# A change to a kernel

A Trainium2 kernel in raw Bass for eight cores. Each change is traced through the code before it is run; then its result is given, and at the end why.

## The inputs

The reference program's inputs, by name, type and shape, before any split over the cores:

~~~text
L0_attn_a_x: float32 [4, 512, 256]
L0_attn_a_qkv_w: float32 [16, 48]
L0_attn_a_conv_w0: float32 [8, 1, 3, 3]
L0_attn_a_conv_b0: float32 [8]
L0_attn_a_conv_w1: float32 [8, 1, 3, 3]
L0_attn_a_conv_b1: float32 [8]
L0_attn_a_proj_w: float32 [16, 16]
L0_attn_a_proj_b: float32 [16]
L0_attn_a_ln_w: float32 [16]
L0_attn_a_ln_b: float32 [16]
L0_attn_b_w_qkv: float32 [768, 256]
L0_attn_b_b_qkv: float32 [768]
L0_ffn_gate_W_packed: int32 [2048, 128]
L0_ffn_gate_scales: float32 [2048, 8]
L0_ffn_up_W_packed: int32 [2048, 128]
L0_ffn_up_scales: float32 [2048, 8]
L0_ffn_down_W_packed: int32 [256, 1024]
L0_ffn_down_scales: float32 [256, 64]
~~~

## The kernel

This version passes the check below. Parts that the changes do not touch are left out, as marked.

~~~python
from contextlib import ExitStack
import numpy as np
import concourse.bass as bass
from concourse import mybir
P = 128
CORES = 8
PAIR = 2
ROWS, D = 512, 256
RT = ROWS // P
OWN = ROWS // PAIR
QT = OWN // P
GRP = 32
OGRP = GRP // PAIR
KT = D // P
CH = 16
HCH = CH // 2
WIN = 8
HALVES = D // (WIN * CH)
WG = RT * HALVES
BLK = WIN * HCH
F = 2048
NCH = F // P
QB = 32
# ... lines 24 to 32 stand in the diff
I_EXP = -8
WB_EXP = 6
MAX_EXP = 8
MQK, MKQ = 2 * P, P // PAIR
C_ID = 0
# ... lines 38 to 53 left out
READY = {piece: n + 1 for n, piece in enumerate(PIECES)}
# ... lines 55 to 57 left out
constants_set clock_words_set blocks_ready second_blocks_ready conv_bias_ready conv_bias_projected conv_bias_taken
raw_scales_in scale_max_ready scale_max_turned scale_max_spread scale_max_all scale_max_taken
var_ready rstd_ready xn_ready xt_ready xt_evacuated xt_lo_ready
# ... lines 61 to 67 stand in the diff
b_weights_f32_in wb_hi_ready wb_lo_ready
b_qk_projected b_rope_sum b_rope_ready b_hi_ready b_lo_ready b_max_row_in
# ... lines 70 to 76 stand in the diff
""".split() + [f"scales_in{n}" for n in range(len(PIECES))]
def program(nc, x, x_rows, a_qkv_blocks, a_shifted_blocks, a_proj_blocks, a_taps, a_conv_bias, a_proj_w, a_rows,
            b_qkv_t, b_bias_t, bv_row, ring_rows, head_picks, gate_words, gate_scale_t, up_words,
            up_scale_t, down_words, down_scale_t, consts, scratch, spill, out):
    f32, f16, bf16, i32 = mybir.dt.float32, mybir.dt.float16, mybir.dt.bfloat16, mybir.dt.int32
# ... lines 82 to 84 left out
    AX = mybir.AxisListType
    ctx = ExitStack()
    with ctx:
        def sb(name, shape, dt=f32):
            return ctx.enter_context(nc.sbuf_tensor(name, shape, dt))
# ... lines 90 to 95 left out
        ident = con[:, C_ID:C_ID + P]
        cos_t = con[:, C_COS:C_COS + ROWS]
        sin_t = con[:, C_SIN:C_SIN + ROWS]
# ... lines 99 to 102 left out
        shifted = sb("shifted", [P, 3, WIN, HCH])
        bdp = sb("bdp", [P, WIN, CH])
# ... lines 105 to 111 stand in the diff
        pb_, lw, lb = (a_row[:, n, :] for n in range(3))
        wb_hi = sb("wb_hi", [P, KT, 5, NH * HD], f16)
        wb_lo = sb("wb_lo", [P, KT, 5, NH * HD], f16)
        bqk = sb("bqk", [P, 2, 2, 2])
        picks = sb("picks", [P, PICKED, 2, 2, 4 * HD], f16)
        bv = sb("bv", [P, NH, HD])
        w_hi = [sb(f"w_hi{m}", [P, 2 * F], f16) for m in range(3)]
        w_lo = [sb(f"w_lo{m}", [P, 2 * F], f16) for m in range(3)]
# ... lines 120 to 133 left out
        X, xn = (row_memory[:, n * RT * D:(n + 1) * RT * D].rearrange("p (j d) -> p j d", j=RT) for n in range(2))
# ... lines 135 to 146 left out
        def part(shape, dt=f32):
            n = int(np.prod(shape[1:]))
            size = n * mybir.dt.size(dt) // 4
# ... lines 150 to 161 left out
        def bank(i, n=1):
            return banks[:, i:i + n, :].rearrange("p a b -> p (a b)")
        def chain(eng, sem):
            count = [0]
            def link(ins):
                count[0] += 1
                ins.then_inc(sem, 1)
                eng.wait_ge(sem, count[0])
# ... lines 170 to 181 left out
        def ln_apply(dve, src, tiles, n=0):
            dve.wait_ge(s["rstd_ready"], n + 1)
            for j in tiles:
                nc.vector.tensor_scalar(xn[:, j, :], src[:, j, :], mv[:, j, 0:1], rstd[:, j:j + 1],
                                        ALU.subtract, ALU.mult).then_inc(s["xn_ready"], 1)
        def keep_clock(o, count):
            for _ in range(count):
                nc.tensor.matmul(o, w_hi[0][:, F - P:F], w_hi[0][:, F - ROWS:F], start=True, stop=True)
        def turned_bank(n, kt):
            return bank((6, 4)[n] + kt)
        def transpose_rows(pe, columns, wait_products, parts):
            keep_clock(bank(0), wait_products)
            for n, tiles in enumerate(parts):
# ... lines 195 to 199 left out
                keep_clock(bank(0), 1)
# ... lines 201 to 204 left out
        a_veps = sb("a_veps", [P, RT])
        a_rstd = sb("a_rstd", [P, RT])
# ... lines 207 to 213 stand in the diff
        raw_scales = score[0][:].rearrange("p a b c -> p (a b c)")[:, 0:3 * P].rearrange("p (m n) -> p m n", m=3)
        mag = [sb(f"mag{n}", [P, 2, PIECE], f16) for n in range(2)]
# ... lines 216 to 218 left out
        gl = [part([P, ROWS]) for _ in range(2)]
        inter = [part([P, ROWS]) for _ in range(R)]
# ... lines 221 to 227 left out
        att, att2, tok = (flat[:, n * RT * D:(n + 1) * RT * D] for n in range(3))
# ... lines 229 to 241 left out
        brt = part([P, HALVES, ROWS])
# ... lines 243 to 293 left out
        def weight_lo(dve, n):
            dve.wait_ge(s["weight_hi_ready"], n + 1)
            nc.vector.tensor_tensor(piece_of(w_lo, n), values_of(n), piece_of(w_hi, n), ALU.subtract
# ... lines 297 to 303 stand in the diff
            for n in HALVED[stage]:
                dve.wait_ge(s["a_product"], WG * stage + 2 * n + 2)
                lower, upper = (prod[stage % 2][:, x * HCH // 2:(x + 1) * HCH // 2, 2 * n:2 * n + 2].rearrange(
                    "p c g b -> p c (g b)") for x in range(2))
                nc.vector.tensor_tensor(lower, lower, upper, ALU.add).then_inc(s["a_halved"], 1)
        def products(dve, stage, groups=range(WG)):
            br = stage % 2
            for g in groups:
# ... lines 312 to 319 left out
                if stage < 2:
                    q, k = by_channel(br, g)
                    a = q.unsqueeze(3).broadcast_to([P, HCH, WIN, WIN])
                    b = k.unsqueeze(2).broadcast_to([P, HCH, WIN, WIN])
                else:
                    a = score[br][:, g].rearrange("p i j -> p j i").unsqueeze(3).broadcast_to([P, WIN, WIN, HCH])
# ... lines 326 to 331 stand in the diff
            for j in range(n * QT, (n + 1) * QT):
                nc.vector.tensor_tensor(X[:, j], X[:, j], a_back[:, j], ALU.add).then_inc(s["x_taken"], 1)
        def prepare():
            with nc.Block() as block:
                @block.sync
                def _(sp):
# ... lines 338 to 345 left out
                    for j in range(RT):
                        sp.dma_start(X[:, j], x[0, j * P:(j + 1) * P]).then_inc(s[f"a_x_in{j}"], 16)
# ... lines 348 to 367 left out
                    sp.dma_start(X, x_rows.rearrange("(j p) w -> p j w", p=P)).then_inc(s["x_rows_in"], 16)
                    t4 = tok.rearrange("p (j c w) -> p j c w", j=RT, c=CH)
                    back = scratch.rearrange("c (q w) -> c q w", w=D)
                    for j in range(QT):
                        dst = scratch[:, j * P * CH:(j + 1) * P * CH].rearrange("c (p w) -> p c w", w=CH)
                        sp.wait_ge(s["a_tok_ready"], j + 1)
                        sp.dma_start(dst, t4[:, j]).then_inc(s[f"a_stored{j // QT}"], 16)
                    for o in range(PAIR):
                        sp.wait_ge(s[f"a_stored{o}"], 16 * QT)
                        for t in range(QT):
                            sp.dma_start(a_back[:, QT * o + t],
                                         back[t * CH // QT:(t + 1) * CH // QT, o * OGRP:(o + 1) * OGRP]
# ... lines 380 to 383 left out
                @block.gpsimd
                def _(pool):
# ... lines 386 to 392 stand in the diff
                        nc.gpsimd.tensor_tensor(a_rstd[:, here], a_veps[:, here], half_neg[:, here], ALU.pow
                                                ).then_inc(s["a_rstd_ready"], 1)
# ... lines 395 to 397 left out
                    nc.gpsimd.tensor_tensor(xt3, xt3, lb.unsqueeze(1).broadcast_to([P, RT * CH, CH]), ALU.add
                                            ).then_inc(s["a_xn_biased"], 1)
                @block.scalar
                def _(act):
# ... lines 402 to 412 left out
                    for kt in range(KT):
                        nc.scalar.copy(xta[:, kt, :], bank(6 + kt)).then_inc(s["a_xt_out"], 1)
# ... lines 415 to 434 left out
                    for br in range(2):
                        act.wait_ge(s["a_score_shifted"], br + 1)
                        nc.scalar.activation(score[br][:], score[br][:], ACT.Exp, scale=scale_a
                                             ).then_inc(s["a_exp_ready"], 1)
                    for br in range(2):
                        act.wait_ge(s["a_summed"], 4 * (3 + br))
                        nc.scalar.copy(window_view(xbr[br], br), bank(2 + br).rearrange(
                            "p (g i c) -> p g i c", g=WG, c=HCH)).then_inc(s["a_branch_ready"], 1)
# ... lines 443 to 448 stand in the diff
                        h = slice(m * RT * D // 2, (m + 1) * RT * D // 2)
                        nc.scalar.activation(att2[:, h], bank(2 + m), ACT.Square).then_inc(s["a_sq_ready"], 1)
                    t4 = tok.rearrange("p (j c w) -> p j c w", j=RT, c=CH)
                    for j in range(QT, RT):
                        act.wait_ge(s["a_tok_ready"], j + 1)
                        act.dma_start(scratch[:, j * P * CH:(j + 1) * P * CH].rearrange("c (p w) -> p c w", w=CH), t4[:, j]
                                      ).then_inc(s[f"a_stored{j // QT}"], 16)
# ... lines 456 to 458 left out
                def _(pe):
# ... lines 460 to 481 left out
                    for a in range(WIN):
                        ins = nc.tensor.matmul(bank(4 + a // 2)[:, a % 2 * 3 * BLK:(a % 2 + 1) * 3 * BLK],
# ... lines 484 to 490 stand in the diff
                        to = range(max(a - 1, 0), min(a + 2, WIN))
                        taps = w2[:, (to[0] - a + 4) * BLK:(to[-1] - a + 5) * BLK]
                        ins = nc.tensor.matmul(bank(2)[:, to[0] * BLK:(to[-1] + 1) * BLK], rows[:, a, :], taps,
                                               start=False, stop=a == WIN - 1, skip_group_check=True)
# ... lines 495 to 517 left out
                    for stage in range(4):
                        sums(stage)
                        if stage == 0:
# ... lines 521 to 527 left out
                            nc.tensor.transpose(bank(4)[0:3, 0:P], smax[:], ident).then_inc(s["scale_max_turned"], 1)
# ... lines 529 to 532 left out
                        if stage == 3:
                            pe.wait_ge(s["conv_bias_taken"], 1)
                            pe.wait_ge(s["scale_max_taken"], 1)
                            pe.wait_ge(s["a_branch_ready"], 1)
                            for g in range(WG):
                                j, h = divmod(g, HALVES)
                                ins = nc.tensor.transpose(bank(4 + h)[0:BLK, j * P:(j + 1) * P],
                                                          xbr[0][:, g].rearrange("p a b -> p (a b)"), ident)
                            ins.then_inc(s["a_branch_t_ready"], 1)
                    pe.wait_ge(s["a_branch_ready"], 2)
                    for a in range(WIN):
                        ins = nc.tensor.matmul(bank(6, 2)[BLK:, a * P:(a + 1) * P],
# ... lines 545 to 558 stand in the diff
                                o = bank(first, 2)[:, (j * HALVES + h) * P:(j * HALVES + h + 1) * P]
                                ins = nc.tensor.matmul(o, brt[:, h, j * P:(j + 1) * P],
                                                       weights[:].rearrange("p a b -> p (a b)"), start=False,
                                                       stop=j % 2 == 1 and h == HALVES - 1, skip_group_check=True)
# ... lines 563 to 565 left out
                def _(dve):
                    link = chain(dve, s["dve_chain"])
                    nc.vector.memset(w_hi[0][:, F - ROWS:F], 0.0).then_inc(s["clock_words_set"], 1)
# ... lines 569 to 582 left out
                    for j in range(RT):
                        if j % QT == 0:
                            dve.wait_ge(s["a_rstd_ready"], j // QT + 1)
# ... lines 586 to 606 left out
                    def take_projected():
                        dve.wait_ge(s["conv_bias_projected"], 1)
                        nc.vector.tensor_tensor(pb_, pb_, bank(5)[:, 0:CH], ALU.add).then_inc(s["conv_bias_taken"], 1)
# ... lines 610 to 612 left out
                    def centre_projection():
                        dve.wait_ge(s["conv_bias_taken"], 1)
                        for rows, w, mean in ((bdp[:], WIN, centre[:]),
                                              (pb_.unsqueeze(1), 1, centre[:, 0:1])):
                            n = rows.shape[0]
                            link(nc.vector.tensor_reduce(mean, rows, AX.X, ALU.add))
                            link(nc.vector.tensor_scalar(mean, mean, -1.0 / CH, None, ALU.mult))
# ... lines 620 to 629 stand in the diff
                                                     ALU.bitwise_and))
                        link(nc.vector.reciprocal(rpow2[:], pow2[:]))
                        link(nc.vector.tensor_scalar(rpow2[:], rpow2[:], 2.0 ** (W_EXP + 14), None, ALU.mult))
                    def softmax(br):
                        s64 = score[br][:].rearrange("p g i j -> p (g i) j")
# ... lines 635 to 637 left out
                        nc.vector.tensor_tensor(s64, S, smx[br][:].unsqueeze(2).broadcast_to([P, WG * WIN, WIN]),
                                                ALU.subtract).then_inc(s["a_score_shifted"], 1)
                    def probabilities(br):
                        s64 = score[br][:].rearrange("p g i j -> p (g i) j")
                        r = rsum[br][:].rearrange("p g i -> p (g i)")
                        dve.wait_ge(s["a_exp_ready"], br + 1)
                        link(nc.vector.tensor_reduce(r, s64, AX.X, ALU.add))
                        link(nc.vector.reciprocal(r, r))
                        nc.vector.tensor_tensor(s64, s64, r.unsqueeze(2).broadcast_to([P, WG * WIN, WIN]), ALU.mult
                                                ).then_inc(s["a_prob_ready"], 1)
                        dve.wait_ge(s["a_prob_ready"], br + 1)
# ... lines 649 to 672 left out
                    link(nc.vector.tensor_tensor(c_dn[:], pow2[:, 0:1], pow2[:, 1:2], ALU.mult))
                    link(nc.vector.tensor_scalar(c_dn[:], c_dn[:], pow2[:, 2:3], 2.0 ** -(W_EXP + I_EXP),
                                                 ALU.mult, ALU.mult))
                    dve.wait_ge(s["attn_b_weights_in"], 16 * 3)
                    link(nc.vector.tensor_scalar(bqk[:], bqk[:], 2.0 ** (X_EXP + WB_EXP), None, ALU.mult))
                    TH = RT * CH // 2
                    full = [P, TH, CH]
# ... lines 680 to 691 stand in the diff
                        h = slice(m * TH, (m + 1) * TH)
                        dve.wait_ge(s["a_sq_ready"], m + 1)
# ... lines 694 to 711 stand in the diff
                                att.rearrange("p (j w c) -> p j w c", j=RT, c=CH)[:, j],
                                xna[:, j, :].rearrange("p (w c) -> p w c", c=CH), ALU.add
# ... lines 714 to 726 left out
        def feed_forward(last):
# ... lines 728 to 735 left out
            with nc.Block() as block:
                @block.sync
                def _(sp):
# ... lines 739 to 748 left out
                def _(pool):
# ... lines 750 to 752 left out
                def _(act):
                    nc.scalar.activation(asked[:], half_neg[:, 0:1], ACT.Gelu_apprx_tanh
                                         ).then_inc(s["gelu_table_asked"], 1)
                    for n, these in enumerate(parts):
                        act.wait_ge(s["xt_ready"], n + 1)
                        cols = slice(these[0] * P, (these[-1] + 1) * P)
                        for kt in range(KT):
                            nc.scalar.copy(xh[:, kt, cols], turned_bank(n, kt)[:, cols]).then_inc(s["xt_evacuated"], 1)
# ... lines 761 to 766 left out
                    def inter_hi(i):
# ... lines 768 to 770 left out
                        nc.scalar.copy(ih[i % R], inter[i % R]).then_inc(s["inter_hi_ready"], 1)
# ... lines 772 to 784 left out
                def _(pe):
# ... lines 786 to 803 left out
                    def down(i):
# ... lines 805 to 812 left out
                        for banks_ in (range(2),) if not end else (range(1), range(1, 2)):
                            for v, ws in ((ih, (w_hi[2], w_lo[2])), (il, (w_hi[2],))):
                                if v is il:
                                    pe.wait_ge(s["inter_lo_ready"], i + 1)
                                for b in banks_:
                                    for j in range(per_bank * b, per_bank * (b + 1)):
                                        for g in range(G):
                                            for w in ws:
                                                c = (i * G + g) * D
                                                ins = nc.tensor.matmul(
# ... lines 823 to 825 left out
                                                    skip_group_check=True)
# ... lines 827 to 845 left out
                def _(dve):
# ... lines 847 to 858 left out
                    for n, these in enumerate(parts):
                        cols = slice(these[0] * P, (these[-1] + 1) * P)
                        for kt in range(KT):
                            dve.wait_ge(s["xt_evacuated"], KT * n + kt + 1)
                            nc.vector.tensor_tensor(xl[:, kt, cols], turned_bank(n, kt)[:, cols], xh[:, kt, cols],
                                                    ALU.subtract).then_inc(s["xt_lo_ready"], 1)
# ... lines 865 to 892 left out
                    for j in range(tiles):
                        dve.wait_ge(s["down_finished"], j // per_bank + 1)
                        nc.vector.scalar_tensor_tensor((xn if last else X)[:, j], down_tile(j), c_dn[:, 0:1], X[:, j],
                                                       ALU.mult, ALU.add).then_inc(s["f_done"], 1)
# ... lines 897 to 926 left out
        pt = [part([P, 2, STRIPS // 2]) for _ in range(PR)]
        padded = part([P, 2 * PR, 2, SIDE], f16)
        ph_w, pl_w = ([padded[:, x * PR + n] for n in range(PR)] for x in range(2))
        ph, pl = ([w[:, :, PAD:] for w in ws] for ws in (ph_w, pl_w))
        nmax = sb("nmax", [P, NH * QT])
        mxh = sb("mxh", [2 * QT, 2, 2, P], f16)
        rec = sb("rec", [P, QT, CHUNK])
# ... lines 934 to 941 stand in the diff
            return bank(n) if which else bank(4 + n // 2)
# ... lines 943 to 951 stand in the diff
            with nc.Block() as block:
                @block.sync
                def _(sp):
# ... lines 955 to 964 left out
                    def stack(t):
# ... lines 966 to 969 left out
                        both = spill[which, heads, :, :, 0:wide(which)].rearrange("n l c r -> (l c) n r")
                        dst = (qs, ks)[which]
                        sp.dma_start(dst[0:2 * HD, heads, :], both).then_inc(stacked, 16)
                        if which:
                            sp.dma_start(dst[2 * HD:4 * HD, heads, :], both).then_inc(stacked, 16)
# ... lines 975 to 1000 left out
                def _(pool):
                    ln_root(pool, range(RT))
                    nc.gpsimd.memset(va[:, :, :, 2 * HD:2 * HD + 1], 1.0).then_inc(s["b_heads_set"], 1)
                    nc.gpsimd.memset(padded[:, :, :, 0:PAD].rearrange("p n s c -> p (n s) c"), 0.0
                                     ).then_inc(s["b_pads_set"], 1)
                    pool.wait_ge(s["b_heads_set"], 1)
                    pool.wait_ge(s["b_pads_set"], 1)
                    for t in range(4):
                        w = wide(turn_of(t)[1])
                        pool.wait_ge(s["b_hi_ready"], t + 1)
# ... lines 1011 to 1017 stand in the diff
                        pool.wait_ge(s["b_phi_ready"], n + 1)
                        if n >= PR:
                            pool.wait_ge(s["b_av_done"], n - PR + 1)
                        mine = slice(0, 1 if n >= NH - SHARED else 2)
                        nc.gpsimd.tensor_tensor(pl[n % PR][:, mine], pt[n % PR][:, mine], ph[n % PR][:, mine], ALU.subtract
                                                ).then_inc(s["b_plo_ready"], 1)
                @block.scalar
                def _(act):
                    nc.scalar.activation(asked[:], half_neg[:, 0:1], ACT.Exp).then_inc(s["exp_table_asked"], 1)
                    act.wait_ge(s["xt_ready"], 1)
                    for kt in range(KT):
                        nc.scalar.copy(in_order(xh[:, kt, :]), by_core(bank(6 + kt))).then_inc(s["xt_evacuated"], 1)
                    def parts_hi(t):
                        w = wide(turn_of(t)[1])
                        act.wait_ge(s["b_rope_ready"], t + 1)
                        nc.scalar.copy(rh[:, t, 0:w], qf[:, t, 0:w]).then_inc(s["b_hi_ready"], 1)
                    def max_hi(q):
                        act.wait_ge(s["b_max_t_ready"], q + 1)
                        if q >= 2:
                            act.wait_ge(s[f"b_max_in{q % 2}"], 32 * (q // 2))
                        nc.scalar.activation(mxh[:, q % 2, 0, :], max_bank(q)[0:2 * QT, 0:P], ACT.Copy,
                                             scale=2.0 ** -MAX_EXP).then_inc(s["b_max_hi"], 1)
                    parts_hi(0)
                    parts_hi(1)
                    for k, (which, n) in enumerate(PICK_ORDER):
# ... lines 1043 to 1046 left out
                        nc.scalar.copy(dst, pick_bank(which, n)[0:4 * HD]).then_inc(s["b_picked_out"], 1)
                    max_hi(0)
                    parts_hi(3)
                    def probabilities(n):
                        act.wait_ge(s["b_kq_ready"], n + 1)
                        if n >= PR:
                            act.wait_ge(s["b_plo_ready"], n - PR + 1)
                        nc.scalar.activation(pt[n % PR].rearrange("p s c -> p (s c)"), column_bank()[:, 0:STRIPS], ACT.Exp,
                                             scale=float(HD) ** -0.5).then_inc(s["b_exp_ready"], 1)
                    def probabilities_hi(n):
                        act.wait_ge(s["b_exp_ready"], n + 1)
                        if n >= PR:
                            act.wait_ge(s["b_av_done"], n - PR + 1)
                        nc.scalar.copy(ph[n % PR], pt[n % PR]).then_inc(s["b_phi_ready"], 1)
                    probabilities(0)
# ... lines 1062 to 1078 stand in the diff
                    def three(o, left, right, wait=False):
                        n = 0
# ... lines 1081 to 1098 left out
                    def project_values(j):
                        three(bank(6 + j // 2)[:, (j % 2) * D:(j % 2 + 1) * D],
                              lambda a, kt: (xh, xl)[a][:, kt, j * P:(j + 1) * P],
                              lambda a, kt: (wb_hi, wb_lo)[a][:, kt, 4, :]).then_inc(s["b_v_ready"], 1)
# ... lines 1103 to 1112 left out
                    def row_scores(n):
                        if n < PICKED:
                            pe.wait_ge(s["b_picked_out"], (3, 5, 6, 6)[n])
                        if n == PICKED:
                            pe.wait_ge(s["b_stacked0"], 16 * 5)
                        if n == HG:
# ... lines 1119 to 1126 stand in the diff
                                             start=False, stop=True, skip_group_check=True
                                             ).then_inc(s["b_qk_ready"], 1)
                    def max_turn(q):
                        pe.wait_ge(s["b_max_taken"], 2 * QT * (q + 1))
                        if q >= 2:
                            pe.wait_ge(s["b_max_lo"], q)
                        nc.tensor.transpose(max_bank(q)[0:2 * QT, 0:P],
                                            nmax[:, 2 * QT * q:2 * QT * (q + 1)], ident
                                            ).then_inc(s["b_max_t_ready"], 1)
                    def column_scores(n):
                        if n:
                            pe.wait_ge(s["b_exp_ready"], n)
                        S = column_bank()
                        if n % 2 == 0:
                            pe.wait_ge(s[f"b_max_in{n // 2 % 2}"], 32 * (n // 4 + 1))
                        for t, (o, w) in KQ_STRIP.items():
                            nc.tensor.matmul(S[:, o:o + w], ks[0:67, n, t * P:(t + 1) * P],
                                             qs[0:67, n, t * MKQ:OWN], start=True, stop=False,
                                             skip_group_check=True)
                            ins = nc.tensor.matmul(S[:, o:o + MKQ], eye_bf, mask_kq,
                                                   start=False, stop=True, skip_group_check=True)
                        ins.then_inc(s["b_kq_ready"], 1)
                    def values(n):
                        if n == 0:
# ... lines 1151 to 1158 stand in the diff
                        for j in range(QT):
                            o = out_bank(n // CHUNK)[:, j, n % CHUNK]
                            for t, (side, at) in KEYS_OF[j].items():
                                for x, part_ in enumerate((ph_w, pl_w)):
                                    ins = nc.tensor.matmul(o, part_[n % PR][:, side, at:at + P], va[:, t, n, 0:OW],
                                                           start=t == 0 and x == 0,
                                                           stop=t == len(KEYS_OF[j]) - 1 and x == 1)
                        ins.then_inc(s["b_av_done"], 1)
                    pe.wait_ge(s["b_max_row_in"], 32)
                    row_scores(0)
                    row_scores(1)
                    pe.wait_ge(s["b_picked_out"], len(PICK_ORDER))
                    project(3)
                    max_turn(0)
# ... lines 1173 to 1201 stand in the diff
                    link = chain(dve, s["dve_chain"])
                    ln_gather(dve, link, range(RT))
                    ln_apply(dve, X, range(RT))
                    for kt in range(KT):
                        dve.wait_ge(s["xt_evacuated"], kt + 1)
                        nc.vector.tensor_tensor(in_order(xl[:, kt, :]), by_core(bank(6 + kt)),
                                                in_order(xh[:, kt, :]), ALU.subtract
                                                ).then_inc(s["xt_lo_ready"], 1)
                    def rope_sums(t):
                        g, which = turn_of(t)
                        w = wide(which)
                        for swap, (dst, table) in enumerate(((qf, cos_t), (rsin, sin_t))):
# ... lines 1214 to 1218 left out
                            nc.vector.scalar_tensor_tensor(o, src, bqk[:, which, swap, g:g + 1], tab,
                                                           ALU.add, ALU.mult).then_inc(s["b_rope_sum"], 1)
# ... lines 1221 to 1237 left out
                    def maxima(n):
                        for k, (t, (o, w)) in enumerate(QK_STRIP.items()):
                            dve.wait_ge(s["b_qk_ready"], QT * n + k + 1)
                            nc.vector.tensor_reduce(nmax[:, QT * n + t:QT * n + t + 1],
                                                    bank(score_base(n), ring)[:, o:o + w], AX.X, ALU.max,
                                                    negate=True).then_inc(s["b_max_taken"], 1)
                    def max_lo(q):
                        dve.wait_ge(s["b_max_hi"], q + 1)
                        if q >= 2:
                            dve.wait_ge(s[f"b_max_in{q % 2}"], 32 * (q // 2))
                        nc.vector.scalar_tensor_tensor(mxh[:, q % 2, 1, :], max_bank(q)[0:2 * QT, 0:P], 2.0 ** -MAX_EXP,
# ... lines 1249 to 1265 stand in the diff
                    rope_sums(3)
                    max_lo(0)
# ... lines 1268 to 1291 stand in the diff
            nc.all_engine_barrier(sems_to_clear=stage_signals)
        prepare()
# ... lines 1294 to 1296 left out
def shape_constants(half):
# ... lines 1298 to 1306 left out
    at = np.arange(ROWS)
    row = (at // GRP) * GRP + place[at % GRP]
# ... lines 1309 to 1322 left out
def kernel(**inputs):
# ... lines 1324 to 1352 left out
    both = np.stack([bias[:, :, 0:2], np.roll(bias[:, :, 0:2], HD // 2, -1)])
# ... lines 1354 to 1371 left out
    for core in range(CORES):
# ... lines 1373 to 1384 left out
    spill = nc.dram_tensor("spill", (2, NH, 2, HD, ROWS), mybir.dt.float16, kind="Internal").ap()
# ... lines 1386 to 1392 left out
~~~

## The check

Each version is built for the chip and then run in the instruction-level simulator with its race detector on. The run must end, and the outputs must be finite and agree with the reference within bounds. A version can fail by a data race, a semaphore race, a deadlock, NaN or inf, wrong values, a read of memory that it has not written, or a refusal by the build. The simulator fills memory that was never written with NaN and refuses most reads of bytes that still belong to an earlier tile.

## Change 1, to the kernel above

~~~diff
--- before.py
+++ after.py
@@ -24,9 +24,10 @@
 NH, HD = 16, 16
 HG = P // HD
 OW = 2 * HD + 1
-CHUNK = 4
+CHUNK = 6
 PR = 3
 EPS = 1e-5
+ROOT_BITS, ROOT_LINE, ROOT_CUBE, ROOT_LAST = 0x5F202000, 1.6808161, 0.70257502, 0.375
 NEG = -1e30
 X_EXP = 11
 W_EXP = 12
@@ -61,7 +62,7 @@
 dve_chain pool_chain
 a_x_in0 a_x_in1 a_x_in2 a_x_in3 a_var_ready a_rstd_ready a_xn_ready a_xt_ready a_xt_out a_xt_placed
 a_qkv_ready a_qkv_out a_conv_ready a_v_out a_product a_halved a_summed a_score_shifted a_exp_ready a_prob_ready a_xn_biased
-a_branch_ready a_branch_t_ready a_branch_t_out a_second_t_out pb_wide_ready a_proj_ready a_weighted_ready
+a_branch_ready a_branch_t_ready a_branch_t_out a_second_t_out a_bias_ready a_proj_ready a_weighted_ready
 a_sq_ready a_att_var a_tok_ready a_stored0 a_stored1
 gate_ready up_ready gelu_table_asked gelu_ready inter_ready inter_hi_ready inter_lo_ready
 down_used down_finished f_done
@@ -70,7 +71,7 @@
 b_picked b_picked_out b_spilled0 b_spilled1 b_spilled2 b_spilled3 b_stacked0 b_stacked1 b_heads_set
 b_v_ready b_v_out b_vhi_ready b_vlo_ready b_qk_ready b_max_taken b_max_t_ready b_max_hi b_max_lo
 b_max_in0 b_max_in1 b_kq_ready b_exp_ready b_phi_ready b_plo_ready b_plo_shared b_av_done
-exp_table_asked b_pads_set b_o_read
+exp_table_asked b_pads_set
 """.split()
 LASTING = """
 x_taken x_rows_in attn_b_weights_in a_back0 a_back1 codes_in0 codes_in1 codes_in2 codes_decoded weight_f32_ready weight_hi_ready weight_lo_ready x_out_stored
@@ -105,7 +106,8 @@
         conv = sb("conv", [P, 2, 3, HCH])
         proj = sb("proj", [CH, CH])
         bdp_w = sb("bdp_w", [P, WIN, CH])
-        pb_wide = sb("pb_wide", [P, ROWS])
+        bias_parts = sb("bias_parts", [P, 2, CH], f16)
+        two_rows = sb("two_rows", [P, P], f16)
         conv_bias = sb("conv_bias", [CH, 1])
         conv_bias_wide = sb("conv_bias_wide", [CH, P])
         a_row = sb("a_row", [P, 3, CH])
@@ -207,7 +209,6 @@
         score = [sb(f"score{br}", [P, WG, WIN, WIN]) for br in range(2)]
         smx = [sb(f"smx{br}", [P, WG * WIN]) for br in range(2)]
         rsum = [sb(f"rsum{br}", [P, WG, WIN]) for br in range(2)]
-        pb_wide_w = score[1][:].rearrange("p g i j -> p (g i j)")
         pb_w = sb("pb_w", [P, CH])
         centre = sb("centre", [P, WIN])
         v16, r16, t16 = (sb(name, [P, RT * CH]) for name in ("v16", "r16", "t16"))
@@ -297,7 +298,7 @@
                                     ).then_inc(s["weight_lo_ready"], 1)
         LATE_AT = dict(zip((0, 1, 3, 4, 5, 7, 8, 9, 11), range(EARLY, len(PIECES))))
         WB_AT, WB_PIECES = NCH - 6, 5
-        HALVED = {0: (0, 1, 2, 3), 3: (2, 3)}
+        HALVED = {0: (0, 1, 2, 3), 3: (1, 2, 3)}
         def halved_by(stage, n):
             return sum(len(HALVED.get(t, ())) for t in range(stage)) + HALVED[stage].index(n) + 1
         def halve(dve, stage):
@@ -326,6 +327,10 @@
                     b = by_token(br, 0)[:, g].unsqueeze(2).broadcast_to([P, WIN, WIN, HCH])
                 nc.vector.tensor_tensor(prod[br][:, :, g].rearrange("p a (b c) -> p a b c", b=WIN), a, b, ALU.mult
                                         ).then_inc(s["a_product"], 1)
+        def second_half(t, f, m):
+            return t[BLK:].rearrange("p f (i a r) -> p f a i r", a=WIN, r=4)[:, f, 4 * m:4 * m + 4]
+        def second_turned(f, m):
+            return bank(6 + m)[BLK:].rearrange("p (a f i r) -> p f a i r", f=2, i=16, r=4)[:, f]
         def add_attention(dve, n):
             dve.wait_ge(s["x_rows_in"], 16)
             dve.wait_ge(s[f"a_back{n}"], 16 * QT)
@@ -386,7 +391,11 @@
                     nc.gpsimd.memset(half_neg[:], -0.5).then_inc(s["constants_set"], 1)
                     nc.gpsimd.memset(zeros[:], 0.0).then_inc(s["constants_set"], 1)
                     nc.gpsimd.memset(ones[:], 1.0).then_inc(s["constants_set"], 1)
-                    pool.wait_ge(s["constants_set"], 3)
+                    nc.gpsimd.memset(two_rows[:], 0.0).then_inc(s["constants_set"], 1)
+                    pool.wait_ge(s["constants_set"], 4)
+                    for n in (0, GRP):
+                        nc.gpsimd.memset(two_rows[n:n + 1], 1.0).then_inc(s["constants_set"], 1)
+                    pool.wait_ge(s["constants_set"], 6)
                     for n in range(2):
                         pool.wait_ge(s["a_var_ready"], n + 1)
                         here = slice(n * QT, (n + 1) * QT)
@@ -443,6 +452,9 @@
                     act.wait_ge(s["a_branch_t_ready"], 1)
                     nc.scalar.copy(brt[0:BLK].rearrange("p a b -> p (a b)"), bank(4, 2)[0:BLK]
                                    ).then_inc(s["a_branch_t_out"], 1)
+                    act.wait_ge(s["a_branch_t_ready"], 2)
+                    for f in range(HALVES):
+                        nc.scalar.copy(second_half(brt, f, 1), second_turned(f, 1)).then_inc(s["a_second_t_out"], 1)
                     weight_hi(act, 0)
                     for m in range(2):
                         act.wait_ge(s["a_proj_ready"], m + 1)
@@ -484,7 +496,7 @@
                                                rows[:, a, :], w2[:, 0:3 * BLK], start=True, stop=True)
                         if a % 2:
                             ins.then_inc(s["a_qkv_ready"], 1)
-                    pe.wait_ge(s["constants_set"], 3)
+                    pe.wait_ge(s["constants_set"], 6)
                     pe.wait_ge(s["a_qkv_out"], 3)
                     nc.tensor.matmul(bank(2), zeros[:, 0:P], zeros[:], start=True, stop=False, skip_group_check=True)
                     for a in range(WIN):
@@ -545,14 +557,13 @@
                                                xbr[1][:, a].rearrange("p a b -> p (a b)"), ident,
                                                start=True, stop=True)
                     ins.then_inc(s["a_branch_t_ready"], 1)
-                    pe.wait_ge(s["pb_wide_ready"], 1)
-                    for m in range(2):
-                        nc.tensor.matmul(bank(2 + m), ident, pb_wide[:], start=True, stop=False,
-                                         skip_group_check=True)
-                    for m in range(2):
-                        nc.tensor.matmul(bank(m), ident, pb_wide_w, start=True, stop=False, skip_group_check=True)
+                    pe.wait_ge(s["a_bias_ready"], 2)
+                    for m in range(4):
+                        nc.tensor.matmul(bank(m).rearrange("p (t c) -> p t c", c=CH), two_rows[:],
+                                         bias_parts[:, 1 - m // 2].unsqueeze(1).broadcast_to([P, ROWS // CH, CH]),
+                                         start=True, stop=False, skip_group_check=True)
                     pe.wait_ge(s["a_branch_t_out"], 1)
-                    pe.wait_ge(s["a_second_t_out"], 1)
+                    pe.wait_ge(s["a_second_t_out"], 2 * HALVES)
                     for first, weights, ready in ((2, bdp, "a_proj_ready"), (0, bdp_w, "a_weighted_ready")):
                         for j in range(RT):
                             for h in range(HALVES):
@@ -620,10 +631,10 @@
                             link(nc.vector.tensor_tensor(rows, rows, mean.unsqueeze(2).broadcast_to([n, w, CH]), ALU.add))
                         link(nc.vector.tensor_tensor(pb_w[:], pb_, lw, ALU.mult))
                         nc.vector.tensor_tensor(bdp_w[:], bdp[:], lw.unsqueeze(1).broadcast_to([P, WIN, CH]), ALU.mult)
-                        for wide_, row in ((pb_wide[:], pb_), (pb_wide_w, pb_w[:])):
-                            ins = nc.vector.tensor_copy(wide_.rearrange("p (t c) -> p t c", c=CH),
-                                                        row.unsqueeze(1).broadcast_to([P, ROWS // CH, CH]))
-                        ins.then_inc(s["pb_wide_ready"], 1)
+                        for n, row in enumerate((pb_, pb_w[:])):
+                            link(nc.vector.tensor_copy(bias_parts[:, n], row))
+                            nc.vector.tensor_tensor(bias_parts[GRP:GRP + 1, n], row[GRP:GRP + 1], bias_parts[GRP:GRP + 1, n],
+                                                    ALU.subtract).then_inc(s["a_bias_ready"], 1)
                     def scale_powers():
                         dve.wait_ge(s["scale_max_taken"], 1)
                         link(nc.vector.tensor_scalar(pow2[:].bitcast(i32), gmax[:].bitcast(i32), 0x7F800000, None,
@@ -680,12 +691,8 @@
                     def half_of(t, m):
                         return t[:, m * RT * D // 2:(m + 1) * RT * D // 2].rearrange("p (t c) -> p t c", c=CH)
                     dve.wait_ge(s["a_branch_t_ready"], 2)
-                    o = brt[BLK:].rearrange("p f (i a r) -> p f a i r", a=WIN, r=4)
-                    for m in range(2):
-                        for f in range(HALVES):
-                            ins = nc.vector.tensor_copy(o[:, f, 4 * m:4 * m + 4], bank(6 + m)[BLK:].rearrange(
-                                "p (a f i r) -> p f a i r", f=2, i=16, r=4)[:, f])
-                    ins.then_inc(s["a_second_t_out"], 1)
+                    for f in range(HALVES):
+                        nc.vector.tensor_copy(second_half(brt, f, 0), second_turned(f, 0)).then_inc(s["a_second_t_out"], 1)
                     decode_values(dve, 0)
                     decode_codes(dve, link, 1)
                     for m in range(2):
@@ -694,18 +701,22 @@
                         nc.vector.tensor_reduce(v16[:, h], half_of(att2, m), AX.X, ALU.add).then_inc(s["a_att_var"], 1)
                     dve.wait_ge(s["a_att_var"], 2)
                     link(nc.vector.tensor_scalar(v16[:], v16[:], 1.0 / CH, EPS, ALU.mult, ALU.add))
-                    link(nc.vector.tensor_scalar(r16[:].bitcast(i32), v16[:].bitcast(i32), -0.5, float(0x5F3759DF),
+                    link(nc.vector.tensor_scalar(r16[:].bitcast(i32), v16[:].bitcast(i32), -0.5, float(ROOT_BITS),
                                                  ALU.mult, ALU.add))
-                    for _ in range(3):
-                        link(nc.vector.scalar_tensor_tensor(t16[:], r16[:], -0.5, r16[:], ALU.mult, ALU.mult))
-                        link(nc.vector.tensor_tensor(t16[:], t16[:], v16[:], ALU.mult))
-                        link(nc.vector.scalar_tensor_tensor(r16[:], t16[:], 1.5, r16[:], ALU.add, ALU.mult))
+                    link(nc.vector.scalar_tensor_tensor(t16[:], r16[:], -ROOT_CUBE, r16[:], ALU.mult, ALU.mult))
+                    link(nc.vector.tensor_tensor(t16[:], t16[:], v16[:], ALU.mult))
+                    link(nc.vector.scalar_tensor_tensor(r16[:], t16[:], ROOT_LINE, r16[:], ALU.add, ALU.mult))
+                    link(nc.vector.tensor_tensor(t16[:], r16[:], r16[:], ALU.mult))
+                    link(nc.vector.tensor_tensor(t16[:], t16[:], v16[:], ALU.mult))
+                    link(nc.vector.scalar_tensor_tensor(t16[:], t16[:], -10.0 / 3.0, t16[:], ALU.add, ALU.mult))
+                    link(nc.vector.scalar_tensor_tensor(r16[:], t16[:], 5.0, r16[:], ALU.add, ALU.mult))
                     dve.wait_ge(s["a_xn_biased"], 1)
                     for m in range(2):
                         h = slice(m * TH, (m + 1) * TH)
                         dve.wait_ge(s["a_weighted_ready"], m + 1)
-                        link(nc.vector.tensor_tensor(half_of(att, m), bank(m).rearrange("p (t c) -> p t c", c=CH),
-                                                     r16[:, h].unsqueeze(2).broadcast_to(full), ALU.mult))
+                        link(nc.vector.scalar_tensor_tensor(
+                            half_of(att, m), bank(m).rearrange("p (t c) -> p t c", c=CH), ROOT_LAST,
+                            r16[:, h].unsqueeze(2).broadcast_to(full), ALU.mult, ALU.mult))
                         for j in range(m * RT // 2, (m + 1) * RT // 2):
                             nc.vector.tensor_tensor(
                                 tok.rearrange("p (j c w) -> p j w c", j=RT, c=CH)[:, j],
@@ -934,8 +945,8 @@
         osc = sb("osc", [P, QT, CHUNK, HD])
         ring = 2
         steps = NH + 2
-        FILLED = {2: 4, 4: 2}
-        LEAD = 4
+        AHEAD = 5
+        PAIRED = 4
         SHARED = 3
         PICK_ORDER = ((1, 0), (0, 0), (1, 1), (1, 2), (1, 3), (0, 2))
         def pick_bank(which, n):
@@ -943,9 +954,9 @@
         def max_bank(q):
             return bank(2) if q else bank(4)
         def score_base(n):
-            return ring * (n % 2) if n < LEAD else 0
+            return ring * (n % 2) if n < PAIRED else 0
         def out_bank(c):
-            return bank(6 + c % 2)[:, 0:QT * CHUNK * OW].rearrange("p (j n c) -> p j n c", j=QT, c=OW)
+            return bank((6, 7, 3)[c])[:, 0:QT * CHUNK * OW].rearrange("p (j n c) -> p j n c", j=QT, c=OW)
         def column_bank():
             return bank(4, 2)
         def attention_b():
@@ -1011,7 +1022,7 @@
                         nc.gpsimd.tensor_tensor(rl[:, t, 0:w], qf[:, t, 0:w], rh[:, t, 0:w], ALU.subtract
                                                 ).then_inc(s["b_lo_ready"], 1)
                     for n in range(NH):
-                        if n == 1:
+                        if n == 2:
                             pool.wait_ge(s["b_vhi_ready"], 1)
                             nc.gpsimd.tensor_tensor(va[:, :, :, HD:2 * HD], vf, va[:, :, :, 0:HD], ALU.subtract
                                                     ).then_inc(s["b_vlo_ready"], 1)
@@ -1062,17 +1073,15 @@
                     max_hi(1)
                     probabilities_hi(0)
                     probabilities(1)
+                    probabilities_hi(1)
                     act.wait_ge(s["b_v_out"], 1)
                     act.wait_ge(s["b_heads_set"], 1)
                     nc.scalar.copy(va[:, :, :, 0:HD], vf).then_inc(s["b_vhi_ready"], 1)
-                    probabilities_hi(1)
-                    max_hi(2)
-                    for n in range(2, steps):
-                        if n < NH:
-                            probabilities(n)
-                            if n % 2 and (n + 1) // 2 + 1 < NH // 2:
-                                max_hi((n + 1) // 2 + 1)
-                            probabilities_hi(n)
+                    for n in range(2, NH):
+                        if n % 2 == 0 and n // 2 + 1 < NH // 2:
+                            max_hi(n // 2 + 1)
+                        probabilities(n)
+                        probabilities_hi(n)
                 @block.tensor
                 def _(pe):
                     transpose_rows(pe, lambda r, kt: r[:, kt * P:(kt + 1) * P], 8, [range(RT)])
@@ -1119,8 +1128,8 @@
                             pe.wait_ge(s["b_stacked1"], 16 * 5)
                         S = bank(score_base(n), ring)
                         for k, (t, (o, w)) in enumerate(QK_STRIP.items()):
-                            if n >= 1 and (n >= LEAD or n % 2 == 0 or n == 3):
-                                pe.wait_ge(s["b_max_taken"], QT * (n - 1 if n >= LEAD else n - 2) + k + 1)
+                            if n >= 2:
+                                pe.wait_ge(s["b_max_taken"], QT * (n - 1 if n > PAIRED else n - 2) + k + 1)
                             nc.tensor.matmul(S[:, o:o + w], qs[0:65, n, t * P:(t + 1) * P], ks[0:65, n, 0:w],
                                              start=True, stop=False, skip_group_check=True)
                             nc.tensor.matmul(S[:, o + w - MQK:o + w], eye_bf, mask_qk,
@@ -1151,8 +1160,6 @@
                             pe.wait_ge(s["b_v_out"], 1)
                             pe.wait_ge(s["b_vlo_ready"], 1)
                             pe.wait_ge(s["b_pads_set"], 1)
-                        if n % CHUNK == 0 and n >= 2 * CHUNK:
-                            pe.wait_ge(s["b_o_read"], n // CHUNK - 1)
                         pe.wait_ge(s["b_plo_ready"], n + 1)
                         if n >= NH - SHARED:
                             pe.wait_ge(s["b_plo_shared"], n - (NH - SHARED) + 1)
@@ -1173,29 +1180,36 @@
                     row_scores(2)
                     row_scores(3)
                     pe.wait_ge(s["b_rope_sum"], 6)
-                    for j in range(2):
-                        project_values(j)
+                    project_values(0)
+                    project_values(1)
+                    row_scores(4)
                     pe.wait_ge(s["b_rope_sum"], 8)
                     column_scores(0)
-                    for j in range(2, RT):
-                        project_values(j)
+                    project_values(2)
                     max_turn(1)
                     column_scores(1)
-                    for n in range(steps):
-                        if n == 0:
-                            keep_clock(bank(3), 2)
-                        if n in FILLED:
-                            keep_clock(bank(3), FILLED[n])
-                        if n % 2 == 0 and 2 <= n and n // 2 + 1 < NH // 2:
+                    row_scores(5)
+                    project_values(3)
+                    row_scores(6)
+                    keep_clock(bank(3), 3)
+                    max_turn(2)
+                    keep_clock(bank(3), 4)
+                    column_scores(2)
+                    row_scores(7)
+                    column_scores(3)
+                    row_scores(8)
+                    values(0)
+                    values(1)
+                    for n in range(4, steps):
+                        if n % 2 == 0 and n < NH - 2:
+                            keep_clock(bank(3), 1)
+                        if n % 2 == 0 and n // 2 + 1 < NH // 2:
                             max_turn(n // 2 + 1)
-                        if n % 2 and n + LEAD < NH:
-                            row_scores(n + LEAD)
-                        if 2 <= n < NH:
+                        if n < NH:
                             column_scores(n)
-                        if n % 2 == 0 and n + LEAD < NH:
-                            row_scores(n + LEAD)
-                        if 0 <= n - 2 < NH:
-                            values(n - 2)
+                        if n + AHEAD < NH:
+                            row_scores(n + AHEAD)
+                        values(n - 2)
                     keep_clock(bank(0), 6)
                 @block.vector
                 def _(dve):
@@ -1249,17 +1263,18 @@
                                                        mxh[:, q % 2, 0, :], ALU.mult, ALU.subtract
                                                        ).then_inc(s["b_max_lo"], 1)
                     def rows_out(c):
-                        dve.wait_ge(s["b_av_done"], CHUNK * (c + 1))
-                        T = out_bank(c)
-                        link(nc.vector.reciprocal(rec[:], T[:, :, :, 2 * HD]))
-                        both = T[:, :, :, 0:2 * HD].rearrange("p j n (x c) -> p (j n) c x", x=2)
-                        nc.vector.tensor_reduce(osc[:].rearrange("p j n c -> p (j n) c"), both, AX.X, ALU.add
-                                                ).then_inc(s["b_o_read"], 1)
-                        dve.wait_ge(s["b_o_read"], c + 1)
-                        link(nc.vector.tensor_tensor(osc[:], osc[:], rec[:].unsqueeze(3).broadcast_to([P, QT, CHUNK, HD]),
-                                                     ALU.mult))
-                        xo = X[:, 0:QT, c * CHUNK * HD:(c + 1) * CHUNK * HD].rearrange("p j (n c) -> p j n c", c=HD)
-                        link(nc.vector.tensor_tensor(xo, xo, osc[:], ALU.add))
+                        size = min(CHUNK, NH - c * CHUNK)
+                        dve.wait_ge(s["b_av_done"], c * CHUNK + size)
+                        T = out_bank(c)[:, :, 0:size]
+                        r, o = rec[:, :, 0:size], osc[:, :, 0:size]
+                        link(nc.vector.reciprocal(r, T[:, :, :, 2 * HD]))
+                        for j in range(QT):
+                            ins = nc.vector.tensor_reduce(o[:, j], T[:, j, :, 0:2 * HD].rearrange(
+                                "p n (x c) -> p n c x", x=2), AX.X, ALU.add)
+                        link(ins)
+                        link(nc.vector.tensor_tensor(o, o, r.unsqueeze(3).broadcast_to([P, QT, size, HD]), ALU.mult))
+                        xo = X[:, 0:QT, c * CHUNK * HD:(c * CHUNK + size) * HD].rearrange("p j (n c) -> p j n c", c=HD)
+                        link(nc.vector.tensor_tensor(xo, xo, o, ALU.add))
                     maxima(0)
                     maxima(1)
                     dve.wait_ge(s["b_qk_projected"], 8)
@@ -1268,24 +1283,26 @@
                     rope_add(3)
                     maxima(2)
                     maxima(3)
+                    maxima(4)
                     values_out(range(2))
                     max_lo(1)
+                    maxima(5)
                     values_out(range(2, RT))
-                    for n in range(steps):
-                        if n + LEAD < NH:
-                            maxima(n + LEAD)
-                            if n % 2 and (n + 1) // 2 + 1 < NH // 2:
-                                max_lo((n + 1) // 2 + 1)
-                        if n in (CHUNK + 2, 2 * CHUNK + 2):
-                            rows_out(n // CHUNK - 1)
-                    rows_out(2)
+                    maxima(6)
+                    for n in range(2, NH - 2):
+                        if n % 2 == 0:
+                            max_lo(n // 2 + 1)
+                        if n + AHEAD < NH:
+                            maxima(n + AHEAD)
+                    rows_out(0)
+                    rows_out(1)
                     for n in range(NH - SHARED, NH):
                         mine = slice(1, 2)
                         dve.wait_ge(s["b_phi_ready"], n + 1)
                         dve.wait_ge(s["b_av_done"], n - PR + 1)
                         nc.vector.tensor_tensor(pl[n % PR][:, mine], pt[n % PR][:, mine], ph[n % PR][:, mine],
                                                 ALU.subtract).then_inc(s["b_plo_shared"], 1)
-                    rows_out(3)
+                    rows_out(2)
                     for j in range(QT):
                         ins = nc.vector.bn_stats(stats[:, j, :], X[:, j, :])
                     link(ins)
~~~

### Trace

1. The hunks, in order.
 - Constants: `CHUNK` 4 to 6; `ROOT_*` added.
 - Semaphore names: `pb_wide_ready` becomes `a_bias_ready`; `b_o_read` goes.
 - SBUF: `pb_wide` [128,512] f32 and the `pb_wide_w` view of `score[1]` go; `bias_parts` and `two_rows` (f16) arrive.
 - `HALVED[3]` gains group 1.
 - `second_half`/`second_turned` views; the copies from banks 6 and 7 are split between ACT and DVE.
 - Pool: three more memsets; `constants_set` reaches 6.
 - PE: bias matmuls into banks 0 to 3; `a_second_t_out` is waited to `2 * HALVES`.
 - DVE: bias parts; a new reciprocal root; `ROOT_LAST` in the product.
 - Attention b: `out_bank` on banks 6, 7, 3; `score_base`, `row_scores` waits, Pool's `va` work, ACT, PE and DVE orders, `rows_out`.

2. Space. `pb_wide` frees 2048 bytes a partition. `two_rows` takes 256, `bias_parts` 64, `rec` 16 more, `osc` 256 more. The total shrinks.

3. Pool constants. `half_neg`, `zeros`, `ones`, `two_rows` give four increments, then `pool.wait_ge(s["constants_set"], 4)`, then rows 0 and 32 are set to 1. The overlapping write by the same engine is separated by that wait, which matters because the Trainium skill says Pool program order does not order the Q7 cores. PE waits for 6 before its first use of `zeros` and later of `two_rows`; nothing in Pool before that needs PE. Closed for printed waits.

4. Bias parts. Are rows 0 and 32 valid under both names? `pb_` comes from a full-partition add of `bank(5)[:, 0:CH]`, and `pb_w` is written with a link. `link(tensor_copy(bias_parts[:, n], row))` writes all 128 partitions, then partition 32 becomes row minus its f16 copy. Both SBUF inputs start at partition 32, the same quadrant, so no hang clause applies. Each subtract adds 1 to `a_bias_ready`; PE waits 2. The other 126 rows are finite and are multiplied by zero.

5. Bias matmul. Contraction over 128 partitions gives `bias_parts[0] + bias_parts[32]` in every output row: high plus low part, about 22 bits. Output is [128,32,16] = 512 fp32, one bank. `1 - m // 2` is 1 for banks 0, 1 (`pb_w`, weighted) and 0 for banks 2, 3 (`pb_`), as the `(2, bdp)`, `(0, bdp_w)` loop expects. `start=True` covers the whole bank, and later matmuls have `start=False`. Banks 2, 3 were read by ACT before `a_branch_ready` 2, which PE waits for. Is `score[1]` needed as an ordering device? `centre_projection` is only edited inside, and the read of the score banks precedes the probabilities that the branch sums need. Closed.

6. Second half. `BLK` = 64. Bank 7 splits as 512 = 4·2·16·4, giving [64,4,16,4]; `brt[64:]` splits as 16·8·4, and `[:, f, 4:8]` gives [64,4,16,4]. ACT reads bank 7 while DVE reads bank 6: different banks, no collision. Each makes two increments; PE waits 4, which only the full set reaches. ACT's wait for `a_branch_t_ready` 2 comes after its own `a_branch_ready` increments, so PE can get there. ACT has already written the lower partitions of the same `brt` columns, so that memory is free.

7. `HALVED[3]`. For n=1 the wait is 8·3 + 2 + 2 = 28 products, made by DVE itself; `halved_by(3, n)` becomes 5, 6, 7 for n = 1, 2, 3, in the order of `for n in HALVED[stage]`. `sums` is left out, so whether it follows the table cannot be read; the helper suggests it does.

8. Root. The seed is bits·(−0.5) + 0x5F202000; the constant fits 24 significant bits. The first step is r(1.6808161 − 0.70257502·v·r²), leaving a relative error below about 1e-3. Then u = v·r², t = (u − 10/3)u, r·(t + 5). At u = 1 this is 8/3, times 0.375 = 1. Expanded, it is (15 − 10u + 3u²)/8, the third-order step, with residue near 1e-9. The factor 0.375 enters in `scalar_tensor_tensor(half_of(att, m), bank(m)..., ROOT_LAST, r16...)`, with one PSUM input, which VectorE allows. Every step is linked.

9. PSUM in attention b. `QT*CHUNK*OW` = 2·6·33 = 396 fp32, inside a bank. Heads 0–5, 6–11, 12–15 go to banks 6, 7, 3, and no bank is reused, so dropping `b_o_read` loses no protection. Bank 3 also holds scores 1 and 3 and takes `keep_clock`. Can a clock matmul wipe output? The loop calls it for even n < 14, last at n=12; `values(12)` runs at n=14. The final `keep_clock(bank(0), 6)` hits bank 0. Its last reader, `maxima(15)`, is behind `max_turn(7)`'s wait for 2·2·8 = 32. Closed.

10. Score waits. n=4 has base 0 and waits QT·2+k+1 for `maxima(2)`, the previous holder of banks 0, 1. n=5 waits for `maxima(4)`, n=6 for `maxima(5)`. n=2, 3 wait for 0, 1. The first `keep_clock(bank(3), 3)` follows `row_scores(6)`, so `maxima(3)` is done. `max_turn(1)` into bank 2 waits 8, which also includes `maxima(3)`.

11. Deadlock before the loop.
 - PE reaches `row_scores(4)`, which waits for stacked heads made from earlier projections, then `column_scores(0)`.
 - DVE's `maxima(4)` needs only that; `values_out(range(2))` needs projections 0 and 1, already issued.
 - `max_lo(1)` needs `max_hi(1)`, which needs `max_turn(1)` and, on ACT, `probabilities(0)`: all available.
 - `row_scores(6)` waits for `maxima(5)`, after `max_lo(1)`.
 - `max_turn(2)` needs 12 maxima and `b_max_lo` 2, both met.
 - `column_scores(2)` needs exp 2, which ACT does before waiting on `b_v_out`. `values_out(range(2, RT))` follows `project_values(3)`.

12. Does moving Pool's `va` work to n=2 block? Pool makes plo(0) and plo(1), then waits for `b_vhi_ready`, which ACT gives after `probabilities_hi(1)`. `column_scores(3)` needs exp 3: `max_hi(2)` has `max_turn(2)`. `probabilities(3)` needs plo 1; `probabilities_hi(3)` needs `values(0)`, which PE issues after `row_scores(8)`; that waits for `maxima(7)`, behind `max_lo(2)`, behind `max_hi(2)`. No cycle.

13. Loop, n=4: `max_turn(3)` needs 16 maxima and `max_lo(2)`; `column_scores(4)` needs exp 4 and `b_max_in0` 64; `row_scores(9)` needs `maxima(8)`. n=5: row 10 needs `maxima(9)`, behind `max_lo(3)`, behind `max_hi(3)`, which ACT reaches after `values(0)`. n=10: row 15 needs `maxima(14)`; `max_turn(6)` needs 28, up to `maxima(13)`. n=12: `max_turn(7)` needs `maxima(15)`, and DVE's n=12 takes `max_lo(7)`. All counts exist.

14. Tail. `rows_out(1)` waits 12, given by `values(11)` at n=13; only then do the shared subtractions for 13 to 15 run, waiting `b_av_done` 11, 12, 13. `values(12)` comes at n=14 without a shared wait, and `values(13)` needs shared 1. No cycle.

15. `rows_out` shapes. Sizes are 6, 6, 4; X columns 0–96, 96–192, 192–256. The reduce takes [128,size,16,2] to [128,size,16] per j. Only the j=1 reduce is linked: is j=0 finished? The Trainium skill gives VectorE a strict FIFO queue, so the later instruction's increment covers the earlier one. `osc` is rewritten only after the linked add.

16. Forecast. No fault follows from the printed lines. The riskiest new access is bank 3, shared by scores, clock matmuls and the last output chunk; `n % 2 == 0 and n < NH - 2` closes it. What remains is the unprinted `sums`, other uses of `constants_set`, and the checker's view of a semaphore raised by two engines. A pass is expected.

Verdict before the run: it passes the check (chance of passing: 80 in 100).

### Result

The version passed the check. It also gave the right result on a Trainium2 chip.

## Why change 1 passed

A near version failed with a data race:

~~~text
RaceCondition: Serialization hazard (Pool instruction with Q7 core 0 writing SBUF partitions 32-47 then Pool instruction with Q7 core 2 writing SBUF partitions 32-47): the earlier instruction is Pool instruction #10 and engine Pool is only synchronized with Pool instructions through #8 when the current instruction issues; two Q7 cores both reading, or both writing, the same 16 SBUF partitions at the same time can corrupt data and hang the Pool engine (seen on trn2 hardware). Make the Pool engine wait for the earlier instruction's completion before it issues the current one.
Earlier instruction:
[cut]
~~~

From that version to this one:

~~~diff
--- before.py
+++ after.py
@@ -396,4 +396,5 @@
                     for n in (0, GRP):
                         nc.gpsimd.memset(two_rows[n:n + 1], 1.0).then_inc(s["constants_set"], 1)
+                    pool.wait_ge(s["constants_set"], 6)
                     for n in range(2):
                         pool.wait_ge(s["a_var_ready"], n + 1)
~~~

The easiest place to break is on Pool, between `nc.gpsimd.memset(two_rows[n:n + 1], 1.0)` and the `ALU.pow` into `a_rstd[:, here]`. The two touch different bytes, so a search for overlapping data finds nothing.

Q7 cores are counted from an operand's start partition. The memset that starts at `GRP`, partition 32, is core 0's work in partitions 32-47. The pow starts at partition 0, so core 2 writes partitions 32-47.

The deciding rule comes from the message: two cores both writing the same 16 partitions can corrupt data and hang Pool unless Pool waits for the first to complete. The Trainium skill supplies the basis, that Pool program order does not order the cores.

In this version `pool.wait_ge(s["constants_set"], 6)` stands before the pow. Six is reached only after both one-row memsets complete. The near version lacks exactly that line, leaving the wait for 4 and then `a_var_ready`, which says nothing about the memsets.

Its message agrees: synchronized through #8, likely the fourth memset, while #10, likely the partition-32 memset, is open. The later instruction is cut off and is likely the pow. The two one-row memsets both run on core 0, so they form no such pair.

The trace in hindsight. The forecast was right, but the trace closed this risk only in part. Step 3 checked the full memset of `two_rows` against its one-row overwrite and gave the wait for 6 to PE alone. It did not set the partition-32 memset against the following pow, nor name Pool's own wait for 6. Step 16 ranked bank 3 as the riskiest access; the near run shows a sharper one.



Step 7 rested on the left-out `sums`, and step 16 listed that and `constants_set` as doubts. The pass settles for the simulator that `sums` agrees with `HALVED` and that `a_second_t_out`, raised by ACT and DVE, is accepted. The chip run gave the right result.

To carry over. When a change adds a Pool write that starts at a nonzero partition, map its Q7 cores from that start and check that Pool itself waits for its completion before a Pool instruction in which another core writes the same 16 partitions, even at different bytes.
